# A change to a kernel

A Trainium2 kernel in Tile for eight cores. Each change is traced through the code before it is run; then its result is given, and at the end why.

## The inputs

From the reference program:

~~~python
kernel_name = 'mk_prb_d1_jaxref_r4_38bd3c'
_drawn_inputs = setup_float32
def setup_float32(seed: int=0):
    np.random.seed(seed)
    _w = jnp.asarray
    def _L0_attn_setup():
        import jax, jax.numpy as jnp
        import numpy as np
        K_FACTOR = 0.5
        key = jax.random.key(0)
        k1, k2, k3, k4 = jax.random.split(key, 4)
        B, S, H, I = (1, 512, 1024, 2752)
        x = jax.random.normal(k1, (B, S, H), dtype=jnp.float32)
        w_gate = jax.random.normal(k2, (I, H), dtype=jnp.float32) * 0.02
        w_up = jax.random.normal(k3, (I, H), dtype=jnp.float32) * 0.02
        w_down = jax.random.normal(k4, (H, I), dtype=jnp.float32) * 0.02
        return {'x': x, 'w_gate': w_gate, 'w_up': w_up, 'w_down': w_down}
    _L0_attn_in = _L0_attn_setup()
    def _L0_ffn_setup():
        import jax, jax.numpy as jnp
        import numpy as np
        HID, INT, LAT, NE, K = (1024, 2048, 512, 8, 2)
        LN_EPS = 1e-05
        def _layernorm(x, gamma, beta):
            mu = jnp.mean(x, axis=-1, keepdims=True)
            var = jnp.var(x, axis=-1, keepdims=True)
            return (x - mu) * jax.lax.rsqrt(var + LN_EPS) * gamma + beta
        key = jax.random.key(0)
        ks = jax.random.split(key, 8)
        s = lambda d: 1.0 / np.sqrt(d)
        return {'hidden_states': jax.random.normal(ks[0], (4, 512, HID), jnp.float32), 'gate_w': jax.random.normal(ks[1], (HID, NE), jnp.float32) * s(HID), 'up_w': jax.random.normal(ks[2], (HID, INT), jnp.float32) * s(HID), 'down_w': jax.random.normal(ks[3], (INT, HID), jnp.float32) * s(INT), 'fc1_w': jax.random.normal(ks[4], (HID, LAT), jnp.float32) * s(HID), 'fc2_w': jax.random.normal(ks[5], (LAT, HID), jnp.float32) * s(LAT), 'expert_w': jax.random.normal(ks[6], (LAT, LAT), jnp.float32), 'ln_gamma': jnp.ones((HID,), jnp.float32), 'ln_beta': jnp.zeros((HID,), jnp.float32)}
    _L0_ffn_in = _L0_ffn_setup()
    _d = {'L0_attn_x': _L0_attn_in['x'], 'L0_attn_w_gate': _L0_attn_in['w_gate'], 'L0_attn_w_up': _L0_attn_in['w_up'], 'L0_attn_w_down': _L0_attn_in['w_down'], 'L0_ffn_gate_w': _L0_ffn_in['gate_w'], 'L0_ffn_up_w': _L0_ffn_in['up_w'], 'L0_ffn_down_w': _L0_ffn_in['down_w'], 'L0_ffn_fc1_w': _L0_ffn_in['fc1_w'], 'L0_ffn_fc2_w': _L0_ffn_in['fc2_w'], 'L0_ffn_expert_w': _L0_ffn_in['expert_w'], 'L0_ffn_ln_gamma': _L0_ffn_in['ln_gamma'], 'L0_ffn_ln_beta': _L0_ffn_in['ln_beta']}
    _x0 = _d['L0_attn_x']
    _d['L0_attn_x'] = jax.random.normal(jax.random.fold_in(jax.random.key(0), 1), (4, 512, 1024), dtype=_x0.dtype)
    del _x0
    return _d
def setup_float32(seed=0):
    import zlib
    import numpy as np
    out = dict(_drawn_inputs(seed))
    spreads = {'L0_ffn_ln_gamma': (1.0, 0.2), 'L0_ffn_ln_beta': (0.0, 0.1)}
    factors = {}
    for name, (base, spread) in spreads.items():
        noise = np.random.default_rng([zlib.crc32(name.encode()), seed]).standard_normal(out[name].shape)
        drawn = base * np.exp(spread * noise) if base else spread * noise
        out[name] = jnp.asarray(drawn.astype(out[name].dtype))
    for name, factor in factors.items():
        out[name] = (out[name] * factor).astype(out[name].dtype)
    return out
def setup_inputs():
    return {k: jnp.asarray(v).astype(jnp.bfloat16) for k, v in setup_float32(0).items()}
~~~

## The kernel

This version passes the check below.

~~~python
from concourse import mybir
import concourse.bass as bass
AF = mybir.ActivationFunctionType
ALU = mybir.AluOpType
BF = mybir.dt.bfloat16
F32 = mybir.dt.float32
I16 = mybir.dt.int16
KB = 1024
I_DIM = 2752
NCH = 22
KEEP0 = 1376
FIRST, SECOND = 1, 0
NCHUNKS = [(0, 512), (512, 512), (1024, 512), (1536, 512), (2048, 512), (2560, 192)]
GP = [(0, 512), (512, 512), (1024, 1024), (2048, 704)]
UP = [(0, 1024), (1024, 1024), (2048, 704)]
GROUPS = [list(range(8))]
def input_shard_spec():
    a8 = ("core_a", "core_b", "hbm")
    return {
        "L0_attn_x": (("core_a", "core_b"), "hbm", None),
        "L0_attn_w_gate": (None, a8),
        "L0_attn_w_up": (None, a8),
        "L0_attn_w_down": (a8, None),
    }
def kernel(tc, ins, outs):
    nc = tc.nc
    x_d = ins["L0_attn_x"][0, :, :].rearrange("(t p) h -> p t h", p=128)
    with tc.sbuf_pool(name="arena", bufs=1) as ar, tc.sbuf_pool(name="small", bufs=1) as sm, tc.psum_pool(
        name="mm", bufs=6
    ) as pm, tc.psum_pool(name="tr", bufs=2) as pt, tc.manual_schedule():
        gT = ar.tile([128, 8, I_DIM], BF, name="gT", offset=0)
        dT = ar.tile([128, 8, NCH, 128], BF, name="dT", offset=0)
        uT = ar.tile([128, 8, I_DIM], BF, name="uT", offset=44 * KB)
        fin = ar.tile([128, 2, 8, 1024], BF, name="fin", offset=44 * KB)
        y = ar.tile([128, 2, 1024], F32, name="y", offset=76 * KB)
        xb = ar.tile([128, 2, 1024], BF, name="xb", offset=84 * KB)
        upw = ar.tile([128, 8, 2048], BF, name="upw", offset=88 * KB)
        dnw = ar.tile([128, 16, 1024], BF, name="dnw", offset=88 * KB)
        fc1 = ar.tile([128, 8, 512], BF, name="fc1", offset=120 * KB)
        exw = ar.tile([128, 4, 512], BF, name="exw", offset=128 * KB)
        fc2 = ar.tile([128, 4, 1024], BF, name="fc2", offset=132 * KB)
        gam = ar.tile([128, 1024], BF, name="gam", offset=120 * KB)
        bet = ar.tile([128, 1024], BF, name="bet", offset=122 * KB)
        x2 = ar.tile([128, 2, 1024], BF, name="x2", offset=124 * KB)
        outp = ar.tile([128, 2, 1024], BF, name="outp", offset=128 * KB)
        S0 = 140 * KB
        W5 = 5632
        s_t = [ar.tile([128, I_DIM], BF, name="s%d" % t, offset=S0 + t * W5) for t in range(2)]
        ab = [ar.tile([128, I_DIM], BF, name="ab%d" % t, offset=S0 + (2 + t) * W5) for t in range(2)]
        su = [ar.tile([128, I_DIM], BF, name="su%d" % t, offset=S0 + (4 + t) * W5) for t in range(2)]
        pT = [ar.tile([128, NCH, 128], BF, name="pT%d" % t, offset=S0 + t * W5) for t in range(2)]
        junk = [ar.tile([128, I_DIM], BF, name="junk%d" % t, offset=S0 + (6 + t) * W5) for t in range(2)]
        g_T = ar.tile([128, I_DIM], BF, name="g_T", offset=S0 + 7 * W5)
        u_T = ar.tile([128, I_DIM], BF, name="u_T", offset=S0 + 4 * W5)
        d_T = ar.tile([128, NCH, 128], BF, name="d_T", offset=S0 + 8 * W5)
        R0 = S0 + 9 * W5
        xT = ar.tile([128, 8, 256], BF, name="xT", offset=R0)
        hT = ar.tile([128, 16, 256], BF, name="hT", offset=R0 + 4 * KB)
        xl = ar.tile([128, 4, 256], BF, name="xl", offset=R0 + 12 * KB)
        eo = ar.tile([128, 4, 256], BF, name="eo", offset=R0 + 14 * KB)
        x1 = ar.tile([128, 2, 1024], BF, name="x1", offset=S0 + 2 * W5)
        xn = ar.tile([128, 2, 1024], BF, name="xn", offset=S0 + 3 * W5)
        rl = ar.tile([128, 2, 512], BF, name="rl", offset=S0 + 1 * W5)
        idn = sm.tile([128, 128], BF, name="idn")
        gw = sm.tile([128, 8, 8], BF, name="gw")
        st = sm.tile([128, 2, 2, 6], F32, name="st")
        mv = sm.tile([128, 2, 2], F32, name="mv")
        rstd = sm.tile([128, 2], F32, name="rstd")
        eps = sm.tile([128, 1], F32, name="eps")
        mhalf = sm.tile([128, 1], F32, name="mhalf")
        lg = sm.tile([128, 2, 8], F32, name="lg")
        t8 = sm.tile([128, 2, 8], F32, name="t8")
        rw = sm.tile([128, 2], F32, name="rw")
        cand = sm.tile([128, 1], F32, name="cand")
        cnt = sm.tile([128, 1], F32, name="cnt")
        okb = sm.tile([128, 1], F32, name="okb")
        nb = sm.tile([128, 1], F32, name="nb")
        asum = sm.tile([128, 1], F32, name="asum")
        q = sm.tile([128, 1], F32, name="q")
        thr = [sm.tile([128, 1], F32, name="thr%d" % t) for t in range(2)]
        upw_d = ins["L0_ffn_up_w"][:, :].rearrange("(c p) f -> p c f", p=128)
        def upw_load(i):
            nc.sync.dma_start(out=upw[:, :, 512 * i : 512 * i + 512], in_=upw_d[:, :, 512 * i : 512 * i + 512])
        for t in range(2):
            nc.sync.dma_start(out=x1[:, t, :], in_=x_d[:, t, :])
        upw_load(0)
        nc.sync.dma_start_transpose(out=g_T[:, None, :], in_=ins["L0_attn_w_gate"][:, :])
        upw_load(1)
        nc.sync.dma_start_transpose(out=u_T[:, None, :], in_=ins["L0_attn_w_up"][:, :])
        upw_load(2)
        upw_load(3)
        def mm_tile():
            return pm.tile([128, 512], F32, name="mmp")
        def tr_tile():
            return pt.tile([128, 8, 128], BF, name="trp")
        nc.gpsimd.memset(idn[:], 0.0)
        nc.gpsimd.affine_select(
            out=idn[:], in_=idn[:], pattern=[[-1, 128]], compare_op=ALU.not_equal, fill=1.0, base=0, channel_multiplier=1
        )
        nc.gpsimd.memset(eps[:], 1e-5)
        nc.gpsimd.memset(mhalf[:], -0.5)
        nc.vector.memset(cand[:], 16384.0)
        nc.vector.memset(nb[:], 0.5 - 16384.0)
        def ln_stats(src, t):
            for c in range(2):
                nc.vector.bn_stats(out=st[:, t, c, :], in_=src[:, t, 512 * c : 512 * c + 512])
            nc.vector.bn_aggr(out=mv[:, t, :], in_=st[:, t, :, :])
            nc.gpsimd.tensor_tensor(out=rstd[:, t : t + 1], in0=mv[:, t, 1:2], in1=eps[:], op=ALU.add)
            nc.gpsimd.tensor_tensor(out=rstd[:, t : t + 1], in0=rstd[:, t : t + 1], in1=mhalf[:], op=ALU.pow)
        def ln_norm(dst, src, t):
            nc.vector.tensor_scalar(
                out=dst[:, t, :],
                in0=src[:, t, :],
                scalar1=mv[:, t, 0:1],
                scalar2=rstd[:, t : t + 1],
                op0=ALU.subtract,
                op1=ALU.mult,
            )
        warm = mm_tile()
        for i in range(7):
            nc.tensor.matmul(warm[:], lhsT=x1[:, 0, 0:128], rhs=x1[:, 0, 0:512], start=(i == 0), stop=(i == 6))
        ln_stats(x1, 0)
        ln_stats(x1, 1)
        for t in range(2):
            ln_norm(xn, x1, t)
            tp = tr_tile()
            for c in range(8):
                nc.tensor.transpose(tp[:, c, :], xn[:, t, 128 * c : 128 * c + 128], idn[:])
            ev = nc.scalar.copy if t == 0 else nc.vector.tensor_copy
            ev(out=xT[:, :, 128 * t : 128 * t + 128], in_=tp[:])
        def gcast(cc, k, dst, src, o, n):
            inc = cc.remote_dma_broadcast_einops(
                dst[:, :, o : o + n], src[:, o : o + n], remote_sem=cc.sems[k], repeat="R p f -> S p R f"
            )
            cc.wait_inc(cc.sems[k], inc, acquire=[dst[:, :, o : o + n]])
        with tc.collective(replica_groups=GROUPS, shared_outs=[gT[:], uT[:]], sems=7) as cc:
            for i, (o, n) in enumerate(GP):
                gcast(cc, i, gT, g_T, o, n)
            for i, (o, n) in enumerate(UP):
                gcast(cc, 4 + i, uT, u_T, o, n)
        for j in range(8):
            ps = mm_tile()
            for b in range(2):
                i = 2 * j + b
                for c in range(8):
                    nc.tensor.matmul(
                        ps[:, 256 * b : 256 * b + 256],
                        lhsT=upw[:, c, 128 * i : 128 * i + 128],
                        rhs=xT[:, c, :],
                        start=(c == 0),
                        stop=(c == 7),
                    )
            nc.scalar.activation(out=rl[:, j % 2, :], in_=ps[:], func=AF.Relu)
            nc.vector.tensor_tensor(
                out=hT[:, 2 * j : 2 * j + 2, :].rearrange("p a b -> p (a b)"), in0=ps[:], in1=rl[:, j % 2, :], op=ALU.mult
            )
        def proj(t, w, o, n):
            ps = mm_tile()
            for c in range(8):
                nc.tensor.matmul(
                    ps[:, 0:n],
                    lhsT=xT[:, c, 128 * t : 128 * t + 128],
                    rhs=w[:, c, o : o + n],
                    start=(c == 0),
                    stop=(c == 7),
                )
            return ps
        def gate(t, k):
            o, n = NCHUNKS[k]
            ps = proj(t, gT, o, n)
            a = nc.scalar.activation(out=s_t[t][:, o : o + n], in_=ps[:, 0:n], func=AF.Silu)
            nc.vector.tensor_scalar(
                out=ab[t][:, o : o + n].bitcast(I16),
                in0=s_t[t][:, o : o + n].bitcast(I16),
                scalar1=0x7FFF,
                scalar2=None,
                op0=ALU.bitwise_and,
            )
            return a
        def d_search(t):
            bit = 16384
            while bit >= 1:
                nc.vector.tensor_scalar(
                    out=junk[0][:].bitcast(I16),
                    in0=ab[t][:].bitcast(I16),
                    scalar1=cand[:],
                    scalar2=None,
                    op0=ALU.is_lt,
                    op1=ALU.add,
                    accum_out=cnt[:],
                )
                nc.vector.tensor_scalar(
                    out=okb[:], in0=cnt[:], scalar1=float(KEEP0), scalar2=float(bit), op0=ALU.is_le, op1=ALU.mult
                )
                last = bit == 1
                nc.vector.scalar_tensor_tensor(
                    out=thr[t][:] if last else cand[:],
                    in0=okb[:],
                    scalar=-1.0 if last else -bit / 2.0,
                    in1=cand[:],
                    op0=ALU.add,
                    op1=ALU.add,
                )
                bit //= 2
                yield
        def a_search(t):
            bit = 16384
            while bit >= 1:
                nc.scalar.activation(
                    out=junk[1][:], in_=ab[t][:].bitcast(I16), func=AF.Sign, bias=nb[:], scale=1.0, accum_out=asum[:]
                )
                nc.scalar.activation(out=q[:], in_=asum[:], func=AF.Sign, bias=1.0, scale=1.0)
                if bit > 1:
                    nc.scalar.activation(out=nb[:], in_=q[:], func=AF.Identity, bias=nb[:], scale=-bit / 2.0)
                bit //= 2
                yield
        ds, as_ = d_search(FIRST), a_search(SECOND)
        def dstep(n=1):
            for _ in range(n):
                next(ds, None)
        def astep(n=1):
            for _ in range(n):
                next(as_, None)
        for k in range(2):
            gate(SECOND, k)
            gate(FIRST, k)
        for k in range(2, 6):
            gate(SECOND, k)
        astep()
        gate(FIRST, 2)
        astep()
        gate(FIRST, 3)
        silu = gate(FIRST, 4)
        astep()
        gate(FIRST, 5)
        def late(load):
            tc.add_manual_dep(
                load.ins,
                silu.ins.name,
                mybir.DependencyInfo(mybir.DependencyClass.Sync, mybir.DependencyReason.DATA),
                reason="load after the gate exchange",
            )
        dnw_d = ins["L0_ffn_down_w"][:, :].rearrange("(c p) f -> p c f", p=128)
        late(nc.sync.dma_start_transpose(out=d_T[:, 0:21, :], in_=ins["L0_attn_w_down"][:, 0:2688]))
        late(nc.sync.dma_start_transpose(out=d_T[:, 21:22, :], in_=ins["L0_attn_w_down"][:, 2624:2752]))
        late(nc.sync.dma_start(out=gw[:], in_=ins["L0_ffn_gate_w"][:, :].rearrange("(c p) f -> p c f", p=128)))
        late(nc.sync.dma_start(out=fc1[:], in_=ins["L0_ffn_fc1_w"][:, :].rearrange("(c p) f -> p c f", p=128)))
        for i in range(4):
            late(nc.sync.dma_start(out=dnw[:, 4 * i : 4 * i + 4, :], in_=dnw_d[:, 4 * i : 4 * i + 4, :]))
        late(nc.sync.dma_start(out=exw[:], in_=ins["L0_ffn_expert_w"][:, :].rearrange("(c p) f -> p c f", p=128)))
        late(nc.sync.dma_start(out=fc2[:], in_=ins["L0_ffn_fc2_w"][:, :].rearrange("(c p) f -> p c f", p=128)))
        with tc.collective(replica_groups=GROUPS, shared_outs=[dT[:]], sems=2) as cc:
            for i in range(2):
                inc = cc.remote_dma_broadcast_einops(
                    dT[:, :, 11 * i : 11 * i + 11, :].rearrange("p r c f -> p r (c f)"),
                    d_T[:, 11 * i : 11 * i + 11, :].rearrange("p c f -> p (c f)"),
                    remote_sem=cc.sems[i],
                    repeat="R p f -> S p R f",
                )
                cc.wait_inc(cc.sems[i], inc, acquire=[dT[:, :, 11 * i : 11 * i + 11, :]])
        for k, (o, n) in enumerate(NCHUNKS):
            for t in (FIRST, SECOND):
                ps = proj(t, uT, o, n)
                nc.vector.tensor_tensor(out=su[t][:, o : o + n], in0=ps[:, 0:n], in1=s_t[t][:, o : o + n], op=ALU.mult)
            dstep()
            astep()
        def latent(src, w, dst, kk, j):
            ps = mm_tile()
            for b in range(2):
                m = 2 * j + b
                for c in range(kk):
                    nc.tensor.matmul(
                        ps[:, 256 * b : 256 * b + 256],
                        lhsT=w[:, c, 128 * m : 128 * m + 128],
                        rhs=src[:, c, :],
                        start=(c == 0),
                        stop=(c == kk - 1),
                    )
            nc.scalar.copy(out=dst[:, 2 * j : 2 * j + 2, :].rearrange("p a b -> p (a b)"), in_=ps[:])
        astep()
        latent(xT, fc1, xl, 8, 0)
        latent(xT, fc1, xl, 8, 1)
        lps = mm_tile()
        for t in range(2):
            for c in range(8):
                nc.tensor.matmul(
                    lps[:, 8 * t : 8 * t + 8],
                    lhsT=xT[:, c, 128 * t : 128 * t + 128],
                    rhs=gw[:, c, :],
                    start=(c == 0),
                    stop=(c == 7),
                )
        dstep(3)
        nc.vector.tensor_copy(out=lg[:].rearrange("p a b -> p (a b)"), in_=lps[:, 0:16])
        for t in range(2):
            nc.vector.max(out=t8[:, t, :], in_=lg[:, t, :])
            nc.vector.tensor_tensor(out=rw[:, t : t + 1], in0=t8[:, t, 0:1], in1=t8[:, t, 1:2], op=ALU.add)
        def ffn_down(pss, t, c0, c1):
            for c in range(c0, c1):
                for hh in range(2):
                    nc.tensor.matmul(
                        pss[hh][:],
                        lhsT=hT[:, c, 128 * t : 128 * t + 128],
                        rhs=dnw[:, c, 512 * hh : 512 * hh + 512],
                        start=(c == 0),
                        stop=(c == 15),
                    )
        def shared_out(pss, t):
            for hh in range(2):
                nc.scalar.copy(out=y[:, t, 512 * hh : 512 * hh + 512], in_=pss[hh][:])
        def routed(t):
            for hh in range(2):
                ps = mm_tile()
                for c in range(4):
                    nc.tensor.matmul(
                        ps[:],
                        lhsT=eo[:, c, 128 * t : 128 * t + 128],
                        rhs=fc2[:, c, 512 * hh : 512 * hh + 512],
                        start=(c == 0),
                        stop=(c == 3),
                    )
                sl = slice(512 * hh, 512 * hh + 512)
                nc.vector.scalar_tensor_tensor(
                    out=y[:, t, sl], in0=ps[:], scalar=rw[:, t : t + 1], in1=y[:, t, sl], op0=ALU.mult, op1=ALU.add
                )
        def mask(t):
            for lo in (0, 1024, 2048):
                hi = min(lo + 1024, I_DIM)
                nc.vector.scalar_tensor_tensor(
                    out=su[t][:, lo:hi],
                    in0=ab[t][:, lo:hi].bitcast(I16),
                    scalar=thr[t][:],
                    in1=su[t][:, lo:hi],
                    op0=ALU.is_ge,
                    op1=ALU.mult,
                )
        def ln_out(t):
            ln_stats(y, t)
            ln_norm(y, y, t)
            nc.gpsimd.tensor_tensor(out=y[:, t, :], in0=y[:, t, :], in1=gam[:], op=ALU.mult)
            nc.gpsimd.tensor_tensor(out=y[:, t, :], in0=y[:, t, :], in1=xb[:, t, :], op=ALU.add)
        def p_transpose(t):
            for g, (c0, n) in enumerate(((0, 8), (8, 8), (16, 6))):
                tp = tr_tile()
                for c in range(c0, c0 + n):
                    col = 128 * c if c < 21 else I_DIM - 128
                    nc.tensor.transpose(tp[:, c - c0, :], su[t][:, col : col + 128], idn[:])
                nc.scalar.copy(out=pT[t][:, c0 : c0 + n, :], in_=tp[:, 0:n, :])
        astep(3)
        sh1 = [mm_tile() for hh in range(2)]
        ffn_down(sh1, FIRST, 0, 16)
        shared_out(sh1, FIRST)
        latent(xl, exw, eo, 4, 0)
        latent(xl, exw, eo, 4, 1)
        dstep(15)
        sh2 = [mm_tile() for hh in range(2)]
        ffn_down(sh2, SECOND, 0, 8)
        routed(FIRST)
        ffn_down(sh2, SECOND, 8, 16)
        astep(15)
        nc.vector.scalar_tensor_tensor(
            out=thr[SECOND][:], in0=q[:], scalar=0.5, in1=nb[:], op0=ALU.mult, op1=ALU.subtract
        )
        shared_out(sh2, SECOND)
        nc.sync.dma_start(out=gam[:], in_=ins["L0_ffn_ln_gamma"][:].partition_broadcast(128))
        nc.sync.dma_start(out=bet[:], in_=ins["L0_ffn_ln_beta"][:].partition_broadcast(128))
        nc.sync.dma_start(out=x2[:], in_=x_d)
        o_d = outs[0].rearrange("a b h -> (a b) h").rearrange("(r t p) h -> p t r h", t=2, p=128)
        with tc.collective(replica_groups=GROUPS, shared_outs=[fin[:]], sems=5) as cc:
            for t in range(2):
                nc.gpsimd.tensor_tensor(out=xb[:, t, :], in0=bet[:], in1=x2[:, t, :], op=ALU.add)
            mask(FIRST)
            p_transpose(FIRST)
            ln_out(FIRST)
            mask(SECOND)
            routed(SECOND)
            ln_out(SECOND)
            for i, (t, lo, n) in enumerate(
                ((FIRST, 0, 512), (FIRST, 512, 512), (SECOND, 0, 512), (SECOND, 512, 256), (SECOND, 768, 256))
            ):
                if i == 1:
                    p_transpose(SECOND)
                ps = mm_tile()
                for c in range(NCH):
                    r0 = 0 if c < 21 else 64
                    nc.tensor.matmul(
                        ps[:, 0:n],
                        lhsT=pT[t][r0:128, c, :],
                        rhs=dT[r0:128, lo // 128 : (lo + n) // 128, c, :],
                        start=(c == 0),
                        stop=(c == NCH - 1),
                    )
                sl = slice(lo, lo + n)
                nc.vector.tensor_tensor(out=outp[:, t, sl], in0=ps[:, 0:n], in1=y[:, t, sl], op=ALU.add)
                inc = cc.remote_dma_broadcast_einops(
                    fin[:, t, :, sl], outp[:, t, sl], remote_sem=cc.sems[i], repeat="R p f -> S p R f"
                )
                cc.wait_inc(cc.sems[i], inc, acquire=[fin[:, t, :, sl]])
                nc.sync.dma_start(out=o_d[:, t, :, sl], in_=fin[:, t, :, sl])
~~~

## The check

Each version is built for the chip and then run in the instruction-level simulator with its race detector on. The run must end, and the outputs must be finite and agree with the reference within bounds. A version can fail by a data race, a semaphore race, a deadlock, NaN or inf, wrong values, a read of memory that it has not written, or a refusal by the build. The simulator fills memory that was never written with NaN and refuses most reads of bytes that still belong to an earlier tile. Tile gives a tile its slot at its first write; tiles of one tag take their slots in the order in which the code first writes them, while other ready work may be reordered; a deadlock over slots is found when the kernel is built.

## Change 1, to the kernel above

~~~diff
--- before.py
+++ after.py
@@ -1,5 +1,6 @@
 from concourse import mybir
 import concourse.bass as bass
+from concourse.libnrt import PhysicalAddress, get_dma_mask_from_physical, logical_to_physical_core_id
 AF = mybir.ActivationFunctionType
 ALU = mybir.AluOpType
 BF = mybir.dt.bfloat16
@@ -10,6 +11,7 @@
 NCH = 22
 KEEP0 = 1376
 FIRST, SECOND = 1, 0
+PARTS = ((FIRST, 0, 512), (FIRST, 512, 512), (SECOND, 0, 512), (SECOND, 512, 256), (SECOND, 768, 256))
 NCHUNKS = [(0, 512), (512, 512), (1024, 512), (1536, 512), (2048, 512), (2560, 192)]
 GP = [(0, 512), (512, 512), (1024, 1024), (2048, 704)]
 UP = [(0, 1024), (1024, 1024), (2048, 704)]
@@ -42,7 +44,6 @@
         gam = ar.tile([128, 1024], BF, name="gam", offset=120 * KB)
         bet = ar.tile([128, 1024], BF, name="bet", offset=122 * KB)
         x2 = ar.tile([128, 2, 1024], BF, name="x2", offset=124 * KB)
-        outp = ar.tile([128, 2, 1024], BF, name="outp", offset=128 * KB)
         S0 = 140 * KB
         W5 = 5632
         s_t = [ar.tile([128, I_DIM], BF, name="s%d" % t, offset=S0 + t * W5) for t in range(2)]
@@ -375,9 +376,7 @@
             mask(SECOND)
             routed(SECOND)
             ln_out(SECOND)
-            for i, (t, lo, n) in enumerate(
-                ((FIRST, 0, 512), (FIRST, 512, 512), (SECOND, 0, 512), (SECOND, 512, 256), (SECOND, 768, 256))
-            ):
+            for i, (t, lo, n) in enumerate(PARTS):
                 if i == 1:
                     p_transpose(SECOND)
                 ps = mm_tile()
@@ -391,9 +390,30 @@
                         stop=(c == NCH - 1),
                     )
                 sl = slice(lo, lo + n)
-                nc.vector.tensor_tensor(out=outp[:, t, sl], in0=ps[:, 0:n], in1=y[:, t, sl], op=ALU.add)
-                inc = cc.remote_dma_broadcast_einops(
-                    fin[:, t, :, sl], outp[:, t, sl], remote_sem=cc.sems[i], repeat="R p f -> S p R f"
-                )
-                cc.wait_inc(cc.sems[i], inc, acquire=[fin[:, t, :, sl]])
+                nc.vector.tensor_tensor(out=fin[:, t, 0, sl], in0=ps[:, 0:n], in1=y[:, t, sl], op=ALU.add)
+            for arm in tc.SwitchCoreId([mybir.EngineType.Pool], n=512):
+                rank = arm.logical % 8
+                first = arm.logical - rank
+                phys = [logical_to_physical_core_id(first + r, arm.node_id_4, trn_type="TRN2") for r in range(8)]
+                masks = [get_dma_mask_from_physical(p, phys[0]) for p in phys]
+                if rank == 0:
+                    cc.wait_entry_barrier(synchronizes=[fin[:, :, 1:8, :]])
+                for i, (t, lo, n) in enumerate(PARTS):
+                    sl = slice(lo, lo + n)
+                    if rank == 0:
+                        cc.wait_inc(
+                            cc.sems[i], sum(m.bit_count() for m in masks[1:]), acquire=[fin[:, t, 1:8, sl]]
+                        )
+                    else:
+                        to = PhysicalAddress.from_phys(phys[0])
+                        cc.remote_dma(
+                            fin[:, t, rank, sl],
+                            fin[:, t, 0, sl],
+                            remote_sem=cc.sems[i],
+                            pid=to.pnc,
+                            routing_id=to.rid,
+                            dma_engine_mask=masks[rank],
+                        )
+            for t, lo, n in PARTS:
+                sl = slice(lo, lo + n)
                 nc.sync.dma_start(out=o_d[:, t, :, sl], in_=fin[:, t, :, sl])
~~~

### Trace

1. The hunks in order.
 - Import: adds `PhysicalAddress`, `get_dma_mask_from_physical` and `logical_to_physical_core_id`.
 - Constants: `PARTS` names the five (t, lo, n) pieces.
 - Arena: `outp` at 128 KB is removed.
 - Loop header: iterates `PARTS`.
 - Loop body: the VectorE add now writes `fin[:, t, 0, sl]` instead of `outp[:, t, sl]`. The broadcast and its five waits are gone.
 - New block: `tc.SwitchCoreId` on Pool. Rank 0 takes an entry barrier and five `wait_inc`. Ranks 1 to 7 each issue five `remote_dma` into rank 0.
 - Final loop: five SP stores read `fin[:, t, :, sl]`, all eight slots, outside the switch.

2. `PARTS` against the old literal: (1,0,512), (1,512,512), (0,0,512), (0,512,256), (0,768,256). These are the same five entries in the same order. Per t the widths are 512+512 = 1024 and 512+256+256 = 1024. `p_transpose(SECOND)` still comes at i = 1, before the first SECOND matmul at i = 2. Nothing changes here.

3. Does removing `outp` leave a reader? Its only uses were the add and the broadcast source, and both are replaced. Its bytes, 128 to 132 KB, overlapped `exw`, whose reads lie in `latent(xl, exw, eo, ...)`. Removing the tile removes a hazard and adds no space. Closed.

4. Is the new VectorE operand legal? `fin[:, t, 0, sl]` is a bf16 SBUF slice of 128 partitions by n, with unit step. The inputs are one PSUM tile `ps` and one SBUF tile `y`, so only one tensor input comes from PSUM. For i = 0, n = 512 fills one 2 KiB bank. For i = 4, n = 256. The output is in SBUF, so the PSUM rule for narrow writes does not apply. Legal.

5. Does the write to slot 0 hit live bytes? `fin` starts at 44 KB and holds 2·8·1024·2 = 32768 bytes per partition, so it covers 44 to 76 KB. `uT` is 8·2752·2 = 44032 bytes from 44 KB, so it covers 44 to 87 KB, and `fin` lies wholly inside it. The last local readers of `uT` are the `proj(t, uT, o, n)` matmuls, whose PSUM results feed `su`. `mask` reads `su`, `p_transpose` reads it next, and the output matmul reads `pT`. The add reads that matmul's `ps`, so on its own core the data chain places it after every `uT` matmul. `y` begins at 76 KB, exactly where `fin` ends. Closed for slot 0.

6. Can slot 0 on rank 0 collide with a remote write? Senders target `fin[:, t, rank, sl]` with rank 1 to 7. The byte offset is t·16 KB + rank·2 KB, so rank 1 starts at 2 KB within each t and rank 7 ends at 16 KB. Slot 0 occupies the first 2 KB of each t. The regions are disjoint.

7. Semaphores: rank 0 waits on `cc.sems[i]` for `sum(m.bit_count() for m in masks[1:])`. Rank r passes `dma_engine_mask=masks[r]` with the same sem index i. If each engine in a mask posts one increment, seven senders meet the sum exactly: first trip sems[0], middle trip sems[2], last trip sems[4]. Five sems are declared, and each has one wait and one DMA per sender. The full count is what is awaited, as the Trainium skill's DMA page requires for landed data. Nonzero ranks neither wait on these sems nor receive increments on them. `bit_count` is agreed by both sides, since both build the same `masks` list. No semaphore fault follows.

8. Could a sender reach rank 0 before rank 0 has finished with `uT`? `wait_entry_barrier(synchronizes=[fin[:, :, 1:8, :]])` appears only in the rank 0 arm. Whether `remote_dma` takes the barrier itself is builder behaviour; the broadcast calls elsewhere show no explicit barrier either. Here rank 0, with no remote DMA in its arm, makes its own call, which fits the printed arm. This line is not visible further, and the verdict cannot rest on it.

9. Source read on ranks 1 to 7: `remote_dma` reads `fin[:, t, 0, sl]`, written by the add under the same name. The dependency VectorE to Pool is tracked by the tile access. The target lies in another core's SBUF. Neither DMA side touches PSUM. Closed.

10. On rank 0, who writes the store's bytes? Piece i = 0 reads slots 0 to 7 of t = 1, columns 0 to 512. Slot 0 comes from the add, and slots 1 to 7 arrive remotely and are acquired by `acquire=[fin[:, t, 1:8, sl]]`. The same holds for i = 2 and i = 4. Rank 0 stores all 2·8·1024 columns, with slot r matching row block r in `o_d`. Its output is complete.

11. On rank 3, who writes them? The only local write to `fin` is slot 0. The arm sends `fin[:, t, 0, sl]` away and contains no receive. No other rank targets rank 3, because `to` is built from `phys[0]`. Yet `nc.sync.dma_start(out=o_d[:, t, :, sl], in_=fin[:, t, :, sl])` stands outside the arm and reads slots 0 to 7. Slots 1 to 7 are 28 KiB per partition over both t, and no line on this core writes them as `fin`.

12. What do those bytes hold? They lie in 44 to 76 KB, and the previous writer is the `uT` broadcast. They are therefore not fresh NaN but the up weights, still belonging to the earlier tile `uT`. Before the change, every core had `cc.wait_inc(..., acquire=[fin[:, t, :, sl]])` after a broadcast with `S p R f`, which filled all eight slots everywhere. That write has been removed for seven of the eight cores. The check refuses most reads of bytes that still belong to an earlier tile.

13. Does slot 0 on rank 3 also carry wrong placement? It holds rank 3's rows, yet the store puts it in row block 0. If the stale read were tolerated, the outputs of ranks 1 to 7 would be finite and wrong. They would do no harm only if the check takes core 0's output alone and accepts stale reads elsewhere. The printed lines do not say which core's output is compared.

14. Weighing: the rank 0 gather has matched counts, disjoint slots and a named acquire. The sender's barrier is possible trouble but cannot be settled from the code. The certain defect on every schedule is the final store on ranks 1 to 7, which reads seven slots that still hold `uT` data. That read is met before any comparison of values, and wrong values rank second. The forecast is a refused read of another tile's bytes, with a real chance of passing if only core 0 matters and ownership of those bytes is taken over by `shared_outs`.

Verdict before the run: it reads memory that it has not written, or goes out of bounds (chance of passing: 32 in 100).

### Result

The version read memory that it had not written, or went out of bounds.

~~~text
concourse.bass_interp.WorkerFailure: Worker process crashed during simulation: 4 (exit code 1)
Worker 4 raised RuntimeError: Attempt to read data for sbuf tensor fin_111 (id: 9) accessed memory that's potentially conflicting with
- uT_110 (line 35, id: 8)
~~~

## Trying a fix

Steps 11 and 12 found it: worker 4 is a sender, and its final store reads `fin_111` slots still holding `uT_110`. The store belongs in the `rank == 0` arm, after its `wait_inc`; issuing it from `nc.gpsimd` keeps the arm on Pool, the only engine switched.

~~~diff
--- before.py
+++ after.py
@@ -405,4 +405,5 @@
                             cc.sems[i], sum(m.bit_count() for m in masks[1:]), acquire=[fin[:, t, 1:8, sl]]
                         )
+                        nc.gpsimd.dma_start(out=o_d[:, t, :, sl], in_=fin[:, t, :, sl])
                     else:
                         to = PhysicalAddress.from_phys(phys[0])
@@ -415,5 +416,2 @@
                             dma_engine_mask=masks[rank],
                         )
-            for t, lo, n in PARTS:
-                sl = slice(lo, lo + n)
-                nc.sync.dma_start(out=o_d[:, t, :, sl], in_=fin[:, t, :, sl])
~~~

Only rank 0 now reads all eight slots, and each store waits for its piece's arm count and for the local add. Ranks 1 to 7 read only slot 0, which they wrote. The first fault may have hidden a wrong count per mask, a missing barrier on a sender, or a comparison of every core's output; ranks 1 to 7 now store none. A Pool DMA inside the arm is a smaller risk. Passing is more likely than not. Chance of passing: 66 in 100.

The patched version passed the check.

The passing run bears out the cause: a store confined to the `rank == 0` arm no longer reads foreign bytes. The patch cures the fault and keeps the gather. It gives up the SP queue, since the five stores now issue from Pool, and ranks 1 to 7 leave their own `outs[0]` unwritten, which the check accepts. The alternative of listing SP in the switch was not tried, and the patched version was not run on a chip.

## Why change 1 failed

The rule comes from the check: most reads of bytes that still belong to an earlier tile are refused. Before the change, each core received all eight slots by the broadcast, and `acquire=[fin[:, t, :, sl]]` made its stores wait for them. The change kept an all-core reader while leaving one receiver.

On a chip the stale read would likely only put meaningless finite rows into those outputs and leave core 0's intact; not run.

The trace in hindsight. Steps 11 and 12 decided it.

Step 5 is false in "the data chain places it after every `uT` matmul": the first add's data chain from `uT` runs through `su[1]` alone; SECOND's `uT` matmuls precede it by TensorE program order.

Step 7 is false in "Nonzero ranks neither wait on these sems": in the failing version the store after the join waits for the largest count over the arms, and the join pads the others up to it. In the patched version the store is inside the arm and waits for that arm's count.

Step 8 rested on unseen builder behaviour, and step 7's count on an assumption of one increment per engine. The patched version keeps both constructions and is clean in the simulator only. The doubt of step 13 is settled as far as the patch goes: no rank but 0 stores any rows, so the misplaced rows are gone, and the check passes without a store by the others.

To carry over. When an all-core broadcast becomes a gather to one core, check every read that still runs on the cores that no longer receive, whether its bytes still belong to an earlier tile or were never written.
